# A change to a kernel

A Trainium2 kernel in raw Bass. Each change is traced through the code before it is run; then its result is given, and at the end why.

## The inputs

The reference program's inputs, by name, type and shape:

~~~text
x: float32 [8, 256, 128]
ctx_512: float32 [8, 1601, 64]
L0_xattn_Wk: float32 [128, 128]
L0_xattn_bk: float32 [128]
L0_xattn_Wq: float32 [128, 128]
L0_xattn_bq: float32 [128]
L0_xattn_Wv: float32 [128, 128]
L0_xattn_bv: float32 [128]
L0_xattn_Wck: float32 [64, 128]
L0_xattn_bck: float32 [128]
L0_xattn_Wcq: float32 [128, 128]
L0_xattn_bcq: float32 [128]
L0_xattn_Wcv: float32 [64, 128]
L0_xattn_bcv: float32 [128]
L0_xattn_Wp: float32 [128, 128]
L0_xattn_bp: float32 [128]
L0_ffn_kernel: float32 [128, 128]
L0_ffn_bias: float32 [128]
L0_ffn_a: float32 [128, 16]
L0_ffn_b: float32 [16, 128]
L1_xattn_ln1_g: float32 [128]
L1_xattn_ln1_b: float32 [128]
L1_xattn_ln2_g: float32 [128]
L1_xattn_ln2_b: float32 [128]
L1_xattn_a1_wq: float32 [16, 128, 32]
L1_xattn_a1_wk: float32 [16, 128, 32]
L1_xattn_a1_wv: float32 [16, 128, 32]
L1_xattn_a1_li1_w: float32 [512, 128]
L1_xattn_a1_li1_b: float32 [128]
L1_xattn_a1_lnx_g: float32 [128]
L1_xattn_a1_lnx_b: float32 [128]
L1_xattn_a1_lny_g: float32 [128]
L1_xattn_a1_lny_b: float32 [128]
L1_xattn_a1_ln3_g: float32 [128]
L1_xattn_a1_ln3_b: float32 [128]
L1_xattn_a1_li2_w: float32 [128, 512]
L1_xattn_a1_li2_b: float32 [512]
L1_xattn_a1_li3_w: float32 [512, 128]
L1_xattn_a1_li3_b: float32 [128]
L1_xattn_a2_wq: float32 [16, 128, 32]
L1_xattn_a2_wk: float32 [16, 64, 32]
L1_xattn_a2_wv: float32 [16, 64, 32]
L1_xattn_a2_li1_w: float32 [512, 128]
L1_xattn_a2_li1_b: float32 [128]
L1_xattn_a2_lnx_g: float32 [128]
L1_xattn_a2_lnx_b: float32 [128]
L1_xattn_a2_lny_g: float32 [64]
L1_xattn_a2_lny_b: float32 [64]
L1_xattn_a2_ln3_g: float32 [128]
L1_xattn_a2_ln3_b: float32 [128]
L1_xattn_a2_li2_w: float32 [128, 512]
L1_xattn_a2_li2_b: float32 [512]
L1_xattn_a2_li3_w: float32 [512, 128]
L1_xattn_a2_li3_b: float32 [128]
L1_ffn_W1: float32 [512, 128]
L1_ffn_b1: float32 [512]
L1_ffn_W2: float32 [128, 512]
L1_ffn_b2: float32 [128]
L2_xattn_Wq: float32 [128, 128]
L2_xattn_bq: float32 [128]
L2_xattn_Wk: float32 [64, 128]
L2_xattn_bk: float32 [128]
L2_xattn_Wv: float32 [64, 128]
L2_xattn_bv: float32 [128]
L2_ffn_w_shared_in: float32 [128, 256]
L2_ffn_w_shared_out: float32 [128, 128]
L2_ffn_w1_shared: float32 [128, 256]
L2_ffn_w2: float32 [8, 128, 128]
L2_ffn_w_gate: float32 [128, 8]
L2_ffn_gate_bias: float32 [8]
L3_xattn_Wq: float32 [128, 128]
L3_xattn_Wkv: float32 [256, 64]
L3_xattn_Wo: float32 [128, 128]
L3_ffn_w_gate: float32 [352, 128]
L3_ffn_w_up: float32 [352, 128]
L3_ffn_w_down: float32 [128, 352]
~~~

## The kernel

This version passes the check below. Parts that the changes do not touch are left out, as marked.

~~~python
from contextlib import ExitStack
import numpy as np
import concourse.bass as bass
from concourse import mybir
F32 = mybir.dt.float32
BF16 = mybir.dt.bfloat16
ALU = mybir.AluOpType
ACT = mybir.ActivationFunctionType
AX_X = mybir.AxisListType.X
RMAX = bass.bass_isa.ReduceOp.max
RADD = bass.bass_isa.ReduceOp.add
P = 128
B = 8
S = 256
QT = S // P
NT = B * QT
TOK = B * S
C = 128
CC = 64
LC = 1601
KT = -(-LC // P)
LCP = KT * P
# ... lines 23 to 32 left out
        sb = self.sb
# ... lines 34 to 43 left out
    def sb(self, name, shape, dt=F32, ctx=None):
        self.made += 1
        return (ctx or self.ctx).enter_context(self.nc.sbuf_tensor(f"{name}_{self.made}", shape, dt))
# ... lines 47 to 93 left out
def normalize(nc, k, src, dst, turns=()):
    n, c = NT, C
    with ExitStack() as ctx:
# ... lines 97 to 116 left out
        if turns:
# ... lines 118 to 125 left out
            def _(act):
                for q in range(NT // 4):
                    act.wait_ge(turned, q + 1)
                    for out, g, b in turns:
# ... lines 130 to 230 left out
def self_attention(nc, k, d, w, causal, scale, xq, xk, wq, wk, wv, qb, kb, vb, y):
# ... lines 232 to 236 left out
    plan = [("project", 0)]
    for u in range(4):
        plan.append(("values", u))
    late = []
    for s in range(nb + 2):
        for j in range(hb):
            h = (s - 2) * hb + j
            if j == 1:
                if 1 <= s <= nb:
                    plan.append(("max_turn", s - 1))
                if s < nb - 1:
                    plan.append(("project", s + 1))
            if s >= 2:
                plan.append(("scores", h))
            if s < nb:
                plan.append(("maxima", s * hb + j))
            if late:
                plan.append(late.pop(0))
            if s >= 2 and h >= 1:
                plan.append(("mask", h - 1))
                if h % hb == 0:
                    plan += [("weigh", h // hb - 1), ("take", h // hb - 1)]
                    late = [("turn", h // hb - 1)]
    plan += late + [("mask", H - 1), ("weigh", nb - 1), ("take", nb - 1), ("turn", nb - 1)]
    ring_steps = [s for s in plan if s[0] in ("project", "maxima", "max_turn")]
# ... lines 262 to 264 left out
    with ExitStack() as ctx:
        def sb(name, shape, dt=F32):
            return k.sb(name, shape, dt, ctx)
# ... lines 268 to 271 left out
        pr = sb("probs", [P, 2 * hb, keys])
# ... lines 273 to 282 left out
        s_full, exp_done, masked, pv_done, o_free, y_full, y_free, rden_ready, max_half, q_half, q2_part, y_half, \
            passed = sems(
            nc, ctx, "s_full", "exp_done", "masked", "pv_done", "o_free", "y_full", "y_free", "rden_ready",
# ... lines 286 to 329 left out
        def _(pe):
# ... lines 331 to 333 left out
            with pe.Fori(0, B) as b:
                for step in plan:
# ... lines 336 to 367 left out
                    elif kind == "scores":
# ... lines 369 to 382 left out
                    elif kind == "weigh":
# ... lines 384 to 389 left out
                        if causal:
                            for o, vh, i in heads:
                                pe.matmul(o, v[:, 0, vh], pr[:, i, 0:S], start=True, stop=True)
                            for o, vh, i in heads:
                                ins = pe.matmul(o[:, P:S], v[:, 1, vh], pr[:, i, S:S + P],
                                                start=False, stop=True, skip_group_check=True)
                        else:
                            for o, vh, i in heads:
                                pe.matmul(o, ones_col[:], pr[:, i, 0:S], start=True, stop=True)
                            for o, vh, i in heads:
                                pe.matmul(o, ones_col[:], pr[:, i, S:2 * S], start=False, stop=True,
# ... lines 401 to 408 left out
                        ins.then_inc(pv_done, 1)
                    elif kind == "turn":
# ... lines 411 to 416 left out
        def _(act):
            act.wait_ge(cleared, START + 2)
            with act.Fori(0, B) as b:
                for step in plan:
# ... lines 421 to 434 left out
                    elif kind == "scores":
                        act.wait_ge(s_full, START + H * b + n + 1)
                        act.wait_ge(pv_done, START + nb * b + max(n // hb - 1, 0))
                        act.activation(pr[:, n % (2 * hb), :], k.ps[:, 2 + n % 2, 0:keys], ACT.Exp,
                                       scale=scale).then_inc(exp_done, 1)
        @block.vector
        def _(dve):
# ... lines 442 to 444 left out
            with dve.Fori(0, B) as b:
                for step in plan:
# ... lines 447 to 466 left out
                    elif kind == "mask" and not causal:
                        i = n % (2 * hb)
                        dve.wait_ge(exp_done, START + H * b + n + 1)
                        dve.wait_ge(pv_done, START + nb * b + max(n // hb - 1, 0))
                        dve.tensor_tensor(pm[:, i, 0:P], pr[:, i, 0:P], mask[:, 0:P], ALU.mult).then_inc(masked, 1)
                        dve.tensor_tensor(pm[:, i, P:3 * P], pr[:, i, S:2 * S], mask[:, P:3 * P],
                                          ALU.mult).then_inc(masked, 1)
                    elif kind == "take":
                        dve.wait_ge(pv_done, START + nb * b + n + 1)
                        dve.wait_ge(y_full, START + nb * b + n)
                        dve.tensor_copy(ot[:], obank).then_inc(o_free, 1)
                    elif kind == "turn":
# ... lines 479 to 495 left out
def cross_attention(nc, k, split, nh, d, scale, ctx_t, q_in, wq, wk, wv, y, ctx_tokens=None):
# ... lines 497 to 523 left out
    turns = lambda g: [("q_turn", g)] + ([("k_turn", g, 0), ("k_turn", g, 1)] if split else [])
    nsplit = 7 if split else 5
    npm = 8 * hb
    def schedule():
        out = []
        def block(g, off, lo, hi):
            for s in turns(g):
                out.append((lo - 1, off, s))
            for n in range(npm):
                out.append((lo + (n + 0.5) * (hi - lo) / npm, off, ("maxima", g, n)))
            out.append((hi, off, ("place_max", g)))
            out.append((hi + 1, off, ("max_turn", g)))
        def queries(at, step):
            out.extend((at + 0.25 * n, 1, s) for n, s in enumerate(first))
            out.extend((at + 1 + step * n, 1, ("split", n)) for n in range(nsplit))
# ... lines 539 to 554 left out
    def plan(last, attend, search):
        out = [(-1 + (n + 1) / (nv + 1), 0, ("values", n)) for n in range(nv)]
        for n in range(ns + 1):
            if n < ns:
                out.append((n, 0, ("scores", n)))
            if n >= 1:
                out.append((n + (0.6 if apart else 0.45), 0, ("weigh", n - 1)))
                if n % gps == 0:
                    if apart:
                        out.append((n + 0.85, 0, ("sum", n // gps - 1)))
                    out.append((n + 0.9, 0, ("take", n // gps - 1)))
                    if n < ns:
                        out.append((n + 1.5, 0, ("turn", n // gps - 1)))
        out.append((0.5, -1, ("turn", no - 1)))
        out = sorted(out + schedule(), key=lambda e: e[0])
        return [(off, s) for _, off, s in out if (last, attend, search)[off + 1]]
# ... lines 571 to 578 left out
    offs = [off for off, s in plan(True, True, True) if s in use]
    assert offs == sorted(offs)
    KDT = BF16 if split else F32
    with ExitStack() as ctx:
        def sb(name, shape, dt=F32):
            return k.sb(name, shape, dt, ctx)
        ctx_a, ctx_b = sb("ctx_a", [P, LCP]), sb("ctx_b", [P, LCP])
        v = sb("v_cur", [P, KT, nh * vw])
        pr = sb("probs", [P, 2, 4 * S])
# ... lines 588 to 612 left out
        s_full, s_free, pv_done, o_free, y_full, y_free, rden_ready, y_half, neg_ready, max_placed, q_half, added, \
            summed, passed = sems(
            nc, ctx, "s_full", "s_free", "pv_done", "o_free", "y_full", "y_free", "rden_ready", "y_half",
# ... lines 616 to 632 left out
        def pair(u):
# ... lines 634 to 636 left out
        def iterations(eng, emit):
            emit(-1, plan(False, False, True))
            emit(0, plan(False, True, True))
            with eng.Fori(1, B - 1) as i:
                emit(i, plan(True, True, True))
            emit(B - 1, plan(True, True, False))
            emit(B, plan(True, False, False))
        @block.sync
        def _(sp):
# ... lines 646 to 653 left out
            def load_b(b):
# ... lines 655 to 659 left out
                if wv is None:
                    sp.wait_ge(pv_done, START + b * ns)
# ... lines 662 to 732 left out
        def _(pe):
            def emit(i0, steps):
                for off, step in steps:
# ... lines 736 to 773 left out
                    elif kind == "maxima":
                        n = step[2]
                        j, qt, (lo, hi) = n // 8, n // 4 % 2, CHUNKS[n % 4]
                        wait_others(pe, b, step, *turns(g))
# ... lines 778 to 800 left out
                    elif kind == "values":
# ... lines 802 to 807 left out
                        for i, (t, lo, hi) in enumerate(vuses[g]):
                            c = P * 2 * i if split else BANK * i
                            ins = pe.matmul(pair(g)[:, c:c + hi - lo], tokens[:, P * t:P * t + P], wv[:, lo:hi],
                                            start=True, stop=True)
                        ins.then_inc(s_full, 1)
                    elif kind == "scores":
# ... lines 814 to 821 left out
                        for i, t, h in squares:
                            m = min(P, LC - P * t)
                            o = pair(u)[0:m, S * i:S * i + S]
                            if split:
                                if h % 2 == 0:
                                    o = pair(u)[0:m, S * i:S * i + 2 * S].rearrange("p (j n) -> p j n", n=S)
# ... lines 828 to 834 left out
                    elif kind == "weigh":
# ... lines 836 to 841 left out
                        for i, t, h in squares:
                            m = min(P, LC - P * t)
                            r = pitch * (h % og)
                            ins = pe.matmul(obank[r:r + vw, 0:S], v[0:m, t, vw * h:vw * h + vw],
                                            pr[0:m, g % 2, S * i:S * i + S], start=(t == 0), stop=(t == KT - 1))
                        ins.then_inc(pv_done, 1)
# ... lines 848 to 853 left out
                    elif kind == "turn":
# ... lines 855 to 864 left out
        def _(act):
            def emit(i0, steps):
                for off, step in steps:
# ... lines 868 to 896 left out
                    elif kind == "values":
# ... lines 898 to 900 left out
                        if split:
                            src = pair(g)[:, 0:2 * P * n].rearrange("p (t c) -> p t c", c=2 * P)[:, :, 0:nh * vw]
                            dst = v[:, t:t + n, :]
                        else:
                            src = pair(g)[:, 0:BANK * n].rearrange("p (t c) -> p t c", c=BANK)[:, :, 0:nh * vw]
                            dst = v[:, t:t + n, :]
                        act.activation(dst, src, ACT.Copy).then_inc(s_free, 1)
                    elif kind == "scores":
                        u = nv + g
                        act.wait_ge(s_full, START + nsu * b + u + 1)
                        act.wait_ge(pv_done, START + ns * b + max(g - 1, 0))
# ... lines 912 to 916 left out
                        act.activation(pr[0:m, g % 2, 0:n], pair(u)[0:m, 0:n], ACT.Exp,
# ... lines 918 to 921 left out
        def _(dve):
            def emit(i0, steps):
                for off, step in steps:
# ... lines 925 to 974 left out
                        if n == 0:
                            dve.wait_ge(neg_ready, START + nb * b + max(g - 1, 0))
                        wait_produced(dve, b, step)
                        i = hb * qt + j
                        dve.tensor_reduce(mx[:, g % 2, i, n % 4:n % 4 + 1], ring(step)[:, 0:hi - lo], AX_X,
                                          ALU.max).then_inc(ring_free[use[step] % 2], 1)
                    elif kind == "place_max":
                        wait_consumed(dve, b, ("maxima", g, npm - 1))
                        wait_consumed(dve, b, ("maxima", g, npm - 2))
                        dve.tensor_reduce(negm[:, g, :], mx[:, g % 2, :, :], AX_X, ALU.max,
                                          negate=True).then_inc(neg_ready, 1)
                    elif kind == "weigh" and apart:
                        a, tiles, _ = group(g)
                        m = min(P, LC - P * tiles[-1])
                        dve.wait_ge(s_free, START + nsu * b + nv + g + 1)
                        o, p = acc[0:m, a % 2, :], pr[0:m, g % 2, :]
                        if g % gps == 0:
                            dve.tensor_copy(o, p).then_inc(added, 1)
                        else:
                            dve.wait_ge(added, START + ns * b + g)
                            dve.tensor_tensor(o, o, p, ALU.add).then_inc(added, 1)
                    elif kind == "take":
                        if apart:
                            dve.wait_ge(summed, START + no * b + g + 1)
                        else:
                            dve.wait_ge(pv_done, START + ns * b + gps * (g + 1))
                        dve.wait_ge(y_full, START + no * b + g)
                        dve.tensor_copy(ot[:], obank).then_inc(o_free, 1)
                    elif kind == "turn":
                        dve.wait_ge(y_full, START + no * b + g + 1)
                        yb = ybank[:, 0:S].rearrange("p (q j n) -> p q j n", q=QT, j=og)
                        if apart:
                            sums = ybank[:, S:2 * S].rearrange("p (q j n) -> p q j n", q=QT, j=og)[:, :, :, 0]
                        else:
                            sums = yb[:, :, :, d]
                        dve.reciprocal(rden[:], sums).then_inc(rden_ready, 1)
                        dve.wait_ge(rden_ready, START + no * b + g + 1)
                        for qt in range(QT):
                            o = y[:, bass.ds(QT * b + qt, 1), d * og * g:d * og * (g + 1)]
                            dve.tensor_tensor(
                                o.rearrange("p t (j n) -> p (t j) n", n=d), yb[:, qt, :, 0:d],
                                rden[:, qt, :].rearrange("p (j n) -> p j n", n=1).broadcast_to([P, og, d]),
                                ALU.mult).then_inc(y_half if qt == 0 else y_free, 1)
            dve.memset(q2[:], 0.0).then_inc(cleared, 1)
            dve.memset((q1 if split else qlo_t)[:], 0.0).then_inc(cleared, 1)
            dve.memset(obank, 0.0).then_inc(o_free, 1)
            dve.wait_ge(cleared, START + 2)
            iterations(dve, emit)
CH = -(-LC // 4)
CHUNKS = [(CH * c, min(CH * c + CH, LC)) for c in range(4)]
PIECES = 6
KPIECE = (0, 1, 0, 1, 2, 0)
QPIECE = (0, 0, 1, 1, 0, 2)
PROWS = 8 * PIECES
SROWS = PROWS + 2
GH = 8
GT = 4
NG = B * GT
PER = KT * GT
LEAD = 8
KT_IN = 16 * 2 * PIECES
def split_plan():
    slots = [(-80.0, ("qproj", 0))] + [(-70.0 + c, ("qproj", c)) for c in range(1, 4)]
    steps = [(-90.0, ("ctx", 0)), (-90.0, ("ctx", 1)), (-89.0, ("ones",)), (-74.0, ("qsplit", 0)), (-73.9, ("qsend", 0)),
             (-42.4, ("qsplit", 1)), (-42.3, ("qsend", 1))]
    for b in range(B):
        at = PER * (b - 1)
        if b >= 2:
            steps.append((at - 34, ("ctx", b)))
        slots += [(at - 22.5 + c, ("kproj", b, c)) for c in range(4)]
        steps += [(at - 17 + 2.4 * i, ("ksplit", b, i)) for i in range(4)]
        for a in range(GT):
            send = at - 7 + 8 * a - (1.5 * a + 2 if b == 0 else 0)
            steps += [(send + (0.65 if b else 0.1) * i, ("ksend", b, a, i)) for i in range(2 * PIECES)]
        slots += [(at + 9.5 + s, ("vproj", b, s)) for s in range(5)]
    for n in range(NG):
        lo = KT * (n - 1) - LEAD
        hi = lo + KT
        steps += [(lo + KT * (i + 0.5) / 32, ("max", n, i)) for i in range(32)]
        steps += [(hi, ("place", n)), (hi + 0.1, ("cut", n)), (hi + 4.6, ("negsend", n))]
# ... lines 1055 to 1061 stand in the diff
        plan += turns
        turns = []
# ... lines 1064 to 1079 stand in the diff
        if step[0] == "max":
            if skip:
                skip = False
                continue
            wide = len(ring) % 2 == 0 and step[2] < 31
            step = step + (2 if wide else 1,)
            skip = wide
        if step[0] in ("max", "turn"):
            ring[step] = len(ring)
        out.append(step)
    return out, slot, ring
def split_cross(nc, k, scale, ctx_t, xt, wq, bq, wk, wv, y):
    plan, slot, ring = split_plan()
    maxes = {}
    for s in plan:
        if s[0] == "max":
            maxes.setdefault(s[1], []).append(s)
    with ExitStack() as ctx:
        def sb(name, shape, dt=F32):
            return k.sb(name, shape, dt, ctx)
        ctx_s = sb("ctx_s", [P, 2, LC])
        kf = sb("kf", [P, LC])
        kp = [sb(f"k{i}", [P, LC], BF16) for i in range(3)]
        kt = sb("kt", [P, 2, GH, LC], BF16)
        qf = y.rearrange("p t c -> p (t c)")
# ... lines 1105 to 1111 stand in the diff
        pc = sb("max_pieces", [P, 2, QT, 8], BF16)
        sg = sb("max_rows", [8, 2, S], BF16)
        ring_full, free_pair, free_one, s_full, s_free, pv_done, taken, rden_ready, y_half, placed, cut = sems(
            nc, ctx, "ring_full", "free_pair", "free_one", "s_full", "s_free", "pv_done", "taken", "rden_ready",
            "y_half", "placed", "cut")
        ones_set, ones_in, o_clear, ctx_in0, ctx_in1, q_cut0, q_cut1, q_in0, q_in1, k_cut, neg_in0, neg_in1 = sems(
            nc, ctx, "ones_set", "ones_in", "o_clear", "ctx_in0", "ctx_in1", "q_cut0", "q_cut1", "q_in0", "q_in1",
            "k_cut", "neg_in0", "neg_in1")
        kt_in = [sems(nc, ctx, *[f"kt_in{u}_{a}" for a in range(GT)]) for u in range(2)]
        ring_free, q_cut = (free_pair, free_one), (q_cut0, q_cut1)
        ctx_in, q_in, neg_in = (ctx_in0, ctx_in1), (q_in0, q_in1), (neg_in0, neg_in1)
        QPART = (slice(0, BANK), slice(BANK, TOK))
        def wait(eng, sem, count):
            if count > 0:
                eng.wait_ge(sem, count)
        def spair(step):
            return k.ps[:, 2 * (slot[step] % 2):2 * (slot[step] % 2) + 2, :]
        def wait_filled(eng, step):
            eng.wait_ge(s_full, slot[step] + 1)
        def wait_drained(eng, step):
            eng.wait_ge(s_free, slot[step] + 1)
        def bank(step, i=0):
            return k.ps[:, 4 + i if ring[step] % 2 == 0 else 6, :]
        def freed(step):
            return ring_free[ring[step] % 2]
        def wait_ring_reuse(pe, step):
            wait(pe, freed(step), ring[step] // 2)
        def wait_ring(eng, step):
            eng.wait_ge(ring_full, ring[step] + 1)
        def wait_consumed(eng, *steps):
            for f in range(2):
                of = [ring[s] for s in steps if ring[s] % 2 == f]
                if of:
                    eng.wait_ge(ring_free[f], max(of) // 2 + 1)
        def item(n, i):
            qt, gg, c, j = i // 16, i // 8 % 2, i // 2 % 4, i % 2
            return j, 2 * (n % GT) + gg, S * (n // GT) + P * qt, min(CH * c, LC - CH)
        obank = k.ps[:, 7, 0:S]
        block = ctx.enter_context(nc.Block())
        @block.sync
        def _(sp):
            for step in plan:
                kind = step[0]
                if kind == "ctx":
                    b = step[1]
                    if b >= 2:
                        wait_filled(sp, ("vproj", b - 2, 4))
                    sp.dma_start(ctx_s[0:CC, b % 2, :], ctx_t[b]).then_inc(ctx_in[b % 2], 16)
                elif kind == "ones":
                    sp.wait_ge(ones_set, 2)
                    for j in range(2):
                        for u in range(2):
                            sp.dma_start(kt[CC * j + PROWS:CC * j + SROWS, u, :, :],
                                         kp[2][0:2 * GH, :]).then_inc(ones_in, 16)
                elif kind == "ksend":
                    b, a, i = step[1], step[2], step[3]
                    p, j = sorted(range(PIECES), key=lambda p: KPIECE[p])[i // 2], i % 2
                    if b >= 2 and i == 0:
                        wait_filled(sp, ("scores", PER * (b - 2) + KT * a + KT - 1))
                    sp.wait_ge(k_cut, 4 * b + (1, 3, 4)[KPIECE[p]])
                    rows = slice(CC * j + 16 * a, CC * j + 16 * a + 16)
                    sp.dma_start(kt[CC * j + 8 * p:CC * j + 8 * p + 8, b % 2, 2 * a:2 * a + 2, :],
                                 kp[KPIECE[p]][rows, :]).then_inc(kt_in[b % 2][a], 16)
                elif kind == "negsend":
                    n = step[1]
                    wait_drained(sp, ("neg", n))
                    for j in range(2):
                        sp.dma_start(qs[CC * j + PROWS:CC * j + SROWS, 2 * (n % GT):2 * (n % GT) + 2,
                                        S * (n // GT):S * (n // GT) + S],
                                     sg[4 * j:4 * j + 4, n % 2, :]).then_inc(neg_in[n % 2], 16)
        @block.tensor
        def _(pe):
            for step in plan:
                kind = step[0]
                if kind == "fill":
                    kind, of = step[1], step[1:]
                    pair = spair(of)
                    wait(pe, s_free, slot[of] - 1)
                    if kind == "qproj":
                        c = of[1]
                        pe.matmul(pair[:, 0, :], wq, xt[:, BANK * c:BANK * c + BANK], start=True,
                                  stop=True).then_inc(s_full, 1)
                    elif kind == "kproj":
                        b, c = of[1], of[2]
                        lo, hi = CHUNKS[c]
                        if b == 0 and c == 0:
                            pe.wait_ge(ones_set, 1)
                        pe.wait_ge(ctx_in[b % 2], 16 * (b // 2) + 16)
                        pe.matmul(pair[:, 0, 0:hi - lo], wk[0:R, :], ctx_s[0:R, b % 2, lo:hi], start=True,
                                  stop=True).then_inc(s_full, 1)
                    elif kind == "vproj":
                        b, s = of[1], of[2]
                        for i, t in enumerate(range(3 * s, min(3 * s + 3, KT))):
                            m = min(P, LC - P * t)
                            ins = pe.matmul(pair[0:m, 0, H * 9 * i:H * 9 * i + H * 9],
                                            ctx_s[0:R, b % 2, P * t:P * t + m], wv[0:R, :], start=True, stop=True)
                        ins.then_inc(s_full, 1)
                    elif kind == "neg":
                        n = of[1]
                        pe.wait_ge(cut, 2 * n + 2)
                        for qt in range(QT):
                            ins = pe.transpose(pair[:, 0, :].bitcast(BF16)[0:8, P * qt:P * qt + P],
                                               pc[:, n % 2, qt, :], k.identb[:])
                        ins.then_inc(s_full, 1)
                    else:
                        u = of[1]
                        n, t = u // KT, u % KT
                        b, a = n // GT, n % GT
                        m = min(P, LC - P * t)
                        if t == 0:
                            pe.wait_ge(neg_in[n % 2], 32 * (n // 2) + 32)
                        for jj in range(4):
                            j, g = jj % 2, 2 * a + jj // 2
                            rows = slice(CC * j, CC * j + SROWS)
                            ins = pe.matmul(pair[0:m, j, S * (jj // 2):S * (jj // 2) + S],
                                            kt[rows, b % 2, g, P * t:P * t + m], qs[rows, g, S * b:S * b + S],
                                            start=True, stop=True)
                        ins.then_inc(s_full, 1)
                elif kind == "max":
                    n, i0, count = step[1], step[2], step[3]
                    b, a = n // GT, n % GT
                    if i0 == 0:
                        pe.wait_ge(kt_in[b % 2][a], KT_IN * (b // 2) + KT_IN)
                        pe.wait_ge(q_in[0 if b < 2 else 1], 16 * 2 * PIECES)
                    wait_ring_reuse(pe, step)
                    for i in range(count):
                        j, g, tok, lo = item(n, i0 + i)
                        rows = slice(CC * j, CC * j + PROWS)
                        ins = pe.matmul(bank(step, i)[:, 0:CH], qs[rows, g, tok:tok + P],
                                        kt[rows, b % 2, g, lo:lo + CH], start=True, stop=True)
                    ins.then_inc(ring_full, 1)
                elif kind == "weigh":
                    u = step[1]
                    n, t = u // KT, u % KT
                    b, a = n // GT, n % GT
                    m = min(P, LC - P * t)
                    if t == 0:
                        if a == 0:
                            wait_drained(pe, ("vproj", b, 4))
                        if n == 0:
                            pe.wait_ge(o_clear, 1)
                        wait(pe, taken, n)
                    wait_drained(pe, ("scores", u))
                    for jj in range(4):
# ... lines 1256 to 1262 stand in the diff
                    pe.wait_ge(taken, n + 1)
                    wait_ring_reuse(pe, step)
                    for i in range(QT):
                        ins = pe.transpose(bank(step)[:, P * i:P * i + P], ot[:, P * i:P * i + P], k.ident[:])
                    ins.then_inc(ring_full, 1)
        @block.scalar
        def _(act):
            for step in plan:
                kind = step[0]
                if kind == "drain":
                    kind, of = step[1], step[1:]
                    pair = spair(of)
                    if kind == "qproj":
                        o = qf[:, BANK * of[1]:BANK * of[1] + BANK]
                        wait_filled(act, of)
                        if bq is None:
                            act.activation(o, pair[:, 0, :], ACT.Copy).then_inc(s_free, 1)
                        else:
                            act.activation(o, pair[:, 0, :], ACT.Identity, bias=bq).then_inc(s_free, 1)
                    elif kind == "kproj":
                        b, c = of[1], of[2]
                        lo, hi = CHUNKS[c]
                        wait(act, k_cut, 4 * b)
                        wait_filled(act, of)
                        act.activation(kf[:, lo:hi], pair[:, 0, 0:hi - lo], ACT.Copy).then_inc(s_free, 1)
                    elif kind == "vproj":
                        b, s = of[1], of[2]
                        tiles = range(3 * s, min(3 * s + 3, KT))
                        n, m = len(tiles), min(P, LC - P * tiles[-1])
                        wait(act, pv_done, PER * (b - 1))
                        wait_filled(act, of)
                        act.activation(v[0:m, b % 2, 3 * s:3 * s + n, :].rearrange("p t c -> p (t c)"),
                                       pair[0:m, 0, 0:H * 9 * n], ACT.Copy).then_inc(s_free, 1)
                    elif kind == "neg":
                        n = of[1]
                        wait(act, neg_in[n % 2], 32 * (n // 2))
                        wait_filled(act, of)
                        act.activation(sg[:, n % 2, :], pair[:, 0, :].bitcast(BF16)[0:8, 0:S],
                                       ACT.Copy).then_inc(s_free, 1)
# ... lines 1302 to 1310 stand in the diff
                    for piece, cuts in ((0, 1), (1, 3), (2, 4)):
                        act.wait_ge(q_cut[part], cuts)
                        for p in range(PIECES):
                            if QPIECE[p] == piece:
                                for j in range(2):
                                    act.dma_start(qs[CC * j + 8 * p:CC * j + 8 * p + 8, :, QPART[part]],
                                                  qp[piece][CC * j:CC * j + CC, QPART[part]]).then_inc(q_in[part], 16)
                elif kind == "take":
                    n = step[1]
                    if n >= 1:
                        wait_ring(act, ("turn", n - 1))
                    act.wait_ge(pv_done, KT * (n + 1))
                    act.activation(ot[:], obank, ACT.Copy).then_inc(taken, 1)
        def split_queries(eng, part):
            o, done = QPART[part], q_cut[part]
            wait_drained(eng, ("qproj", 0 if part == 0 else 3))
            eng.tensor_copy(qp[0][:, o], qf[:, o]).then_inc(done, 1)
            eng.wait_ge(done, 1)
            eng.tensor_tensor(qf[:, o], qf[:, o], qp[0][:, o], ALU.subtract).then_inc(done, 1)
            eng.wait_ge(done, 2)
            eng.tensor_copy(qp[1][:, o], qf[:, o]).then_inc(done, 1)
            eng.wait_ge(done, 3)
            eng.tensor_tensor(qp[2][:, o], qf[:, o], qp[1][:, o], ALU.subtract).then_inc(done, 1)
        def split_keys(eng, b, i):
            if i == 0:
                wait_drained(eng, ("kproj", b, 3))
                if b:
                    for a in range(GT):
                        eng.wait_ge(kt_in[(b - 1) % 2][a], KT_IN * ((b - 1) // 2) + KT_IN)
                eng.tensor_copy(kp[0][:], kf[:]).then_inc(k_cut, 1)
            else:
                eng.wait_ge(k_cut, 4 * b + i)
                if i == 1:
                    eng.tensor_tensor(kf[:], kf[:], kp[0][:], ALU.subtract).then_inc(k_cut, 1)
                elif i == 2:
                    eng.tensor_copy(kp[1][:], kf[:]).then_inc(k_cut, 1)
                else:
                    if b == 0:
                        eng.wait_ge(ones_in, 16 * 4)
                    eng.tensor_tensor(kp[2][:], kf[:], kp[1][:], ALU.subtract).then_inc(k_cut, 1)
        @block.vector
        def _(dve):
            dve.memset(obank, 0.0).then_inc(o_clear, 1)
            for step in plan:
                kind = step[0]
                if kind == "qsplit" and step[1] == 0:
                    split_queries(dve, 0)
                elif kind == "ksplit" and step[1] == 0:
                    split_keys(dve, 0, step[2])
                elif kind == "max":
                    n, i0, count = step[1], step[2], step[3]
                    wait(dve, placed, n - 1)
                    wait_ring(dve, step)
                    if count == 2:
                        src = k.ps[:, 4:6, 0:CH]
                    else:
                        src = bank(step)[:, 0:CH].rearrange("p (a n) -> p a n", a=1)
                    dve.tensor_reduce(mx[:, n % 2, i0:i0 + count], src, AX_X, ALU.max).then_inc(freed(step), 1)
                elif kind == "place":
                    n = step[1]
                    wait_consumed(dve, *maxes[n])
                    wait(dve, cut, 2 * (n - 1))
                    dve.tensor_reduce(negm[:, n % 2, :].rearrange("p (q j) -> p q j", j=2),
                                      mx[:, n % 2, :].rearrange("p (q c j) -> p q j c", c=4, j=2), AX_X, ALU.max,
                                      negate=True).then_inc(placed, 1)
                elif kind == "turn":
                    n = step[1]
                    b, a = n // GT, n % GT
                    wait_ring(dve, step)
                    yb = bank(step)[:, 0:S].rearrange("p (q j n) -> p q j n", q=QT, j=4)
                    if n >= 1:
                        dve.wait_ge(y_half, n)
                        wait_consumed(dve, ("turn", n - 1))
                    dve.reciprocal(rden[:], yb[:, :, :, 8]).then_inc(rden_ready, 1)
                    dve.wait_ge(rden_ready, n + 1)
                    for qt in range(QT):
                        o = y[:, QT * b + qt, 32 * a:32 * a + 32].rearrange("p (j n) -> p j n", n=8)
                        r = rden[:, qt, :].rearrange("p (j n) -> p j n", n=1).broadcast_to([P, 4, 8])
                        dve.tensor_tensor(o, yb[:, qt, :, 0:8], r,
                                          ALU.mult).then_inc(y_half if qt == 0 else freed(step), 1)
        @block.gpsimd
        def _(pool):
            pool.memset(ctx_s[CC:R, :, :], 1.0).then_inc(ones_set, 1)
            pool.memset(kp[2][0:2 * GH, :], 1.0).then_inc(ones_set, 1)
            for step in plan:
# ... lines 1396 to 1451 left out
        sb = lambda name, shape: k.sb(name, shape, F32, ctx)
# ... lines 1453 to 1533 left out
def normalize_context(nc, k, ctx_tokens, g_col, b_col, out_t):
    with ExitStack() as ctx:
        sb = lambda name, shape: [k.sb(f"{name}{u}", shape, F32, ctx) for u in range(2)]
# ... lines 1537 to 1543 left out
        last = LC - LCP + P
        block = ctx.enter_context(nc.Block())
        @block.sync
        def _(sp):
            sp.wait_ge(padded, START + 3)
            with sp.Fori(0, B // 2) as i:
                for u in range(2):
# ... lines 1551 to 1554 left out
                    sp.dma_start(c[u][0:last, KT - 1, :], ctx_tokens[b][LCP - P:LC, :]).then_inc(c_in[u], 16)
# ... lines 1556 to 1631 left out
def route(nc, k, logits, w):
    E = 8
    with ExitStack() as ctx:
        sb = lambda name, shape: k.sb(name, shape, F32, ctx)
# ... lines 1636 to 1641 left out
        def _(dve):
# ... lines 1643 to 1650 left out
            for j in range(E):
                if j:
                    steps.append(lambda j=j: dve.tensor_tensor(
                        beat[:, :, 0:j], p[:, :, j:j + 1].broadcast_to([P, NT, j]), p[:, :, 0:j], ALU.is_gt))
                if j < E - 1:
                    steps.append(lambda j=j: dve.tensor_tensor(
                        beat[:, :, j + 1:E], p[:, :, j:j + 1].broadcast_to([P, NT, E - 1 - j]), p[:, :, j + 1:E],
                        ALU.is_ge))
                steps.append(lambda j=j: dve.memset(beat[:, :, j:j + 1], 0.0))
                steps.append(lambda: dve.tensor_tensor(rank[:], rank[:], beat[:], ALU.add))
            steps.append(lambda: dve.scalar_tensor_tensor(out=w, in0=rank[:], scalar=2.0, in1=p[:], op0=ALU.is_lt,
# ... lines 1662 to 1668 left out
        def _(act):
            act.wait_ge(dve_step, 2)
            act.activation(p[:], p[:], ACT.Exp).then_inc(exped, 1)
# ... lines 1672 to 1701 left out
def layer0(nc, k, a, xn):
    with ExitStack() as c0:
        sb = lambda name, shape, dt=F32: k.sb(name, shape, dt, c0)
# ... lines 1705 to 1725 left out
        at = sb("xa_t", [16, TOK])
# ... lines 1727 to 1730 left out
        linear_channels(nc, k, [(wa[:], xt, at, None, 16)], ACT.Copy)
        linear_tokens(nc, k, C, [(tile_of(xt), wf[:]), (tile_of(at), wb[:])], bf[:], **residual(k))
def mha_end(nc, k, a, p, x, y, xn, xt, big, xo):
    with ExitStack() as ctx:
        sb = lambda name, shape: k.sb(name, shape, F32, ctx)
# ... lines 1736 to 1755 left out
        sb = lambda name, shape, dt=F32: k.sb(name, shape, dt, c0)
# ... lines 1757 to 1799 left out
        sb = lambda name, shape, dt=F32: k.sb(name, shape, dt, c0)
# ... lines 1801 to 1814 left out
        sb = lambda name, shape, dt=F32: k.sb(name, shape, dt, c0)
# ... lines 1816 to 1825 left out
        sb = lambda name, shape, dt=F32: k.sb(name, shape, dt, c0)
# ... lines 1827 to 1843 left out
        sb = lambda name, shape, dt=F32: k.sb(name, shape, dt, c0)
# ... lines 1845 to 1852 left out
        sb = lambda name, shape, dt=F32: k.sb(name, shape, dt, c0)
# ... lines 1854 to 1949 left out
~~~

## The check

Each version is built for the chip and then run in the instruction-level simulator with its race detector on. The run must end, and the outputs must be finite and agree with the reference within bounds. A version can fail by a data race, a semaphore race, a deadlock, NaN or inf, wrong values, a read of memory that it has not written, or a refusal by the build. The simulator fills memory that was never written with NaN and refuses most reads of bytes that still belong to an earlier tile. The race detector takes semaphore waits and drains, with what follows from them, as order. Queue order serves between TensorE's matmuls and transposes, except in the row-tile case below; on another engine it does not order a compute instruction's write after an earlier compute instruction's read, whatever the distance. It also counts as data races, when nothing orders them, two engines on one PSUM bank and 32-partition quadrant, reads included; two matmuls from different row tiles of one tiling mode into one bank and quadrant; and two Pool instructions in which different Q7 cores both read or both write the same 16 partitions, the cores being counted from each operand's start partition. A wait on an engine's compute instruction covers its earlier compute instructions. Most reads of SBUF or PSUM bytes last written under another tensor's name are refused, padding included.

## Change 1, to the kernel above

~~~diff
--- before.py
+++ after.py
@@ -1055,7 +1055,7 @@
         slots.append((hi + 4.5, ("neg", n)))
     slots = sorted(slots + [(u, ("scores", u)) for u in range(NG * KT)], key=lambda e: e[0])
     steps.sort(key=lambda e: e[0])
-    plan, turns = [], []
+    plan, turns, held = [], [], []
     for i, (_, step) in enumerate(slots):
         until = slots[i + 1][0] - 1 if i + 1 < len(slots) else 1e9
         plan.append(("fill",) + step)
@@ -1064,16 +1064,19 @@
         while steps and steps[0][0] < until:
             plan.append(steps.pop(0)[1])
         if i >= 2 and slots[i - 2][1][0] == "scores":
-            u = slots[i - 2][1][1]
-            plan.append(("weigh", u))
-            if u % KT == KT - 1:
-                turns = [("turn", u // KT)]
+            held.append(slots[i - 2][1][1])
+            if len(held) == 2 or held[-1] % KT == KT - 1:
+                plan += [("weigh", u) for u in held]
+                if held[-1] % KT == KT - 1:
+                    turns = [("turn", held[-1] // KT)]
+                held = []
         if i:
             plan.append(("drain",) + slots[i - 1][1])
         if turns:
             plan.append(("take", turns[0][1]))
     last = NG * KT - 1
-    plan += [("weigh", last - 1), ("drain", "scores", last), ("weigh", last), ("take", NG - 1), ("turn", NG - 1)]
+    plan += [("weigh", u) for u in held + [last - 1]]
+    plan += [("drain", "scores", last), ("weigh", last), ("take", NG - 1), ("turn", NG - 1)]
     slot = {step: i for i, (_, step) in enumerate(slots)}
     out, ring, skip = [], {}, False
     for step in plan:
@@ -1105,7 +1108,7 @@
         qp = [sb(f"q{i}", [P, TOK], BF16) for i in range(3)]
         qs = sb("qs", [P, GH, TOK], BF16)
         v = sb("v_cur", [P, 2, KT, H * 9])
-        pr = sb("probs", [P, 3, 4 * S])
+        pr = sb("probs", [P, 4, 4 * S])
         ot = sb("ot", [P, S])
         rden = sb("rden", [P, QT, 4])
         mx, negm = sb("mx", [P, 2, 32]), sb("negm", [P, 2, 8])
@@ -1256,7 +1259,7 @@
                         j, h = jj % 2, 4 * a + jj
                         at = 2 * S * j + S * (jj // 2)
                         ins = pe.matmul(obank[32 * jj:32 * jj + 9, :], v[0:m, b % 2, t, 9 * h:9 * h + 9],
-                                        pr[0:m, u % 3, at:at + S], start=(t == 0), stop=(t == KT - 1))
+                                        pr[0:m, u % 4, at:at + S], start=(t == 0), stop=(t == KT - 1))
                     ins.then_inc(pv_done, 1)
                 elif kind == "turn":
                     n = step[1]
@@ -1302,9 +1305,9 @@
                     else:
                         u = of[1]
                         m = min(P, LC - P * (u % KT))
-                        wait(act, pv_done, u - 2)
+                        wait(act, pv_done, u - 3)
                         wait_filled(act, of)
-                        act.activation(pr[0:m, u % 3, :], pair[0:m].rearrange("p a n -> p (a n)"), ACT.Exp,
+                        act.activation(pr[0:m, u % 4, :], pair[0:m].rearrange("p a n -> p (a n)"), ACT.Exp,
                                        scale=scale).then_inc(s_free, 1)
                 elif kind == "qsend":
                     part = step[1]
~~~

### Trace

1. Diff, in order.
 - Hunk 1 adds a list `held` to the planner.
 - Hunk 2 emits "weigh" steps two at a time, or at once at the end of a group, and changes the closing tail. It touches plan order only.
 - Hunk 3 grows `pr` from 3 to 4 slots of 4*S F32.
 - Hunk 4 makes the PE read `pr[0:m, u % 4, ...]`.
 - Hunk 5 makes the exponential write `pr[0:m, u % 4, :]` and wait for `pv_done` at u - 3 instead of u - 2.

2. Constants: LC=1601, KT=13, GT=4, NG=32, PER=52, scores u = 0..415. In each group of 13 the weighs pair as t=(0,1),(2,3),...,(10,11), with t=12 alone. Since `held[-1] % KT == KT - 1` flushes at t=12, `held` is empty when the next group begins, so no pair spans two groups and `turns` never has to hold two entries.

3. First trips. Call the slot of u=0 s0. At iteration s0+2 `held`=[0], so nothing is emitted. At slot(1)+2, `held`=[0,1] and weighs 0 and 1 go out, followed by the drain of the previous slot. Is any weigh lost when `slots[i - 2]` is a neg or vproj slot? The branch is skipped and `held` survives to the next iteration that takes it. Every score but the last two is appended exactly once.

4. The tail. Which slots are last? The last neg has n=31: lo=382, hi=395, position 399.5. The last vproj is at 312+13.5=325.5. So the final slots are scores 413, 414, 415. At the final iteration `slots[i-2]` is 413. Group 31 starts at 403, so 413 has t=10. Pair (411,412) has t=8,9 and was flushed before, hence `held`=[413]. The tail is `held + [last - 1]` = [413, 414], then drain 415, weigh 415, take 31, turn 31. Drain 414 was appended in the final iteration, ahead of weigh 414. All 416 weighs appear once, in ascending order.

5. Buffer reuse in `pr`. The exponential for u writes slot u % 4, last read by weigh u-4. `wait(act, pv_done, u - 3)` requires u-3 completed weighs, that is 0..u-4, because each weigh increments once at its last matmul.
 - u=3 waits for 0 and is skipped; slot 3 is fresh.
 - u=4 waits for 1: weigh 0 has read slot 0.
 - u=200 waits for 197: weigh 196 (slot 0) is done.
 - u=415 waits for 412: weigh 411 (slot 3) is done.
 A write of u=4 after the write of u=0 is ordered too, through weigh 0, which itself waited for `s_free`. The count matches the new depth exactly.

6. Read after write. Weigh u keeps `wait_drained(pe, ("scores", u))`, which is `s_free` at slot+1. The paired second weigh goes through the same code with its own u. Rows: t=12 has m=1601-1536=65, used alike by the exponential (`m = min(P, LC - P * (u % KT))`) and by the matmul. No NaN row of the new fourth slot is read: rows 65..127 of a t=12 tile stay outside `0:m`, and a t<12 use writes all 128 rows first.

7. Deadlock: can Act need a weigh that PE holds behind something needing Act? Act's drain of u at slot s needs weigh u-4. That weigh is emitted at the latest together with u-3, at iteration slot(u-3)+2 <= s-1. Until then PE has passed fill s-1, whose `wait(pe, s_free, slot[of] - 1)` needs drains through slot s-3 only. Drain s is not among them. The weigh's own drained wait concerns slots <= i-2, which fill i already required. With non-score slots in between, the distance only grows.
 Had the depth stayed at three, drain u would have needed weigh u-3, which can be emitted together with u-2 at iteration s, after fill s; that fill needs only drains through s-2. The extra slot leaves more slack.

8. Other waits on `pv_done`.
 - Take n waits for 13*(n+1). The flush at t=12 puts weigh 13n+12 in the same iteration as before, and take follows it.
 - Vproj b waits for 52*(b-1). Its first slot is at 52*(b-1)+9.5, while weigh 52*(b-1)-1 ends its group and is emitted two slots after its score, so it is well ahead. For b=1 the wait is 0. For b=7 it is 312, with vproj near 321.5.
 The next group's first weigh waits for `taken` at n. Take n-1 lies earlier in the plan than the delayed weigh 13n, and its own wait for turn n-2 is met by a turn long past. `o_clear` is untouched.

9. Turn timing. `turns` is set only with the t=12 weigh, in the same iteration as in the old code, and is consumed after the next fill. The relative order of max and turn steps is therefore unchanged, so the `ring` numbers and the wide/skip pairing stay the same. Is `obank` overwritten before take? Weigh of t=0 for group n is now one score later than before, still behind `wait(pe, taken, n)`.

10. PSUM. Weighs write bank 7 at quadrants 32*jj, all from operands starting at row 0, in ascending u, with `start` at t=0. Two weighs back to back in one bank are accumulations in TensorE order. The Trainium skill's PSUM page says matmuls land in issue order and that a non-first matmul adds where the bits are set. Other PE work between uses other banks: pairs in 0..3, ring in 4..6. Act reads bank 7 only in take, after `pv_done`, and PE re-enters after `taken`. No two engines meet there.

11. Hidden orders that the earlier weigh gave? `v[b % 2]` is guarded by step 8, `kt` by `wait_filled` on scores, `ctx_s` by vproj fills, and `ot` by the turn's `ring_full`. None rests on where a weigh stood. Part of the Pool body is not printed; it cannot be judged here.

12. Space: growth is 4*256*4 = 4096 bytes per partition. Printed tiles of `split_cross`, with H=16 from h = 4*a+jj: ctx_s 12808, kf 6404, kp 9606, kt 51232, qp 12288, qs 32768, v 14976, pr 16384, ot 1024, sg 1024, small ones about 416; together 158930 bytes. The SBUF page gives about 208 KiB usable, 212992 bytes, which leaves about 54000 for the outer tiles. xt and y take 8192 each. The other live tiles are not printed, so the total stays open; a refusal would need nearly 38000 bytes more.

13. Operands: `pr` stays F32 in SBUF, read as a moving operand of 256 columns, legal as before; indices 0..3 fit the new shape.

14. Weighing: plan completeness, buffer distance, progress and bank use all close. The riskiest new access is the exponential's write to `pr[:, u % 4]` against the delayed weigh u-4, closed by `wait(act, pv_done, u - 3)`. What remains is the unprinted SBUF total. The forecast is a pass.

Verdict before the run: it passes the check (chance of passing: 90 in 100).

### Result

The version passed the check. It also gave the right result on a Trainium2 chip.

## Why change 1 passed

A near version deadlocked:

~~~text
DeadlockException: Deadlock detected!
simulate(): machine quiescent with 6 timeline(s) still parked — deadlock:
  The program has branches, so an instruction said to be still to come may never run.
  Core 0: ACT is stuck at I-10184 (Activation, kernel.py:1326): pv_done (Sem142) is 415 and must be >= 416. Everything found on this core that adds to it has run; PE I-8505 (Matmult, kernel.py:1261) is the last in program order.
[cut]
~~~

From that version to this one:

~~~diff
--- before.py
+++ after.py
@@ -1076,5 +1076,5 @@
             plan.append(("take", turns[0][1]))
     last = NG * KT - 1
-    plan += [("weigh", u) for u in held or [last - 1]]
+    plan += [("weigh", u) for u in held + [last - 1]]
     plan += [("drain", "scores", last), ("weigh", last), ("take", NG - 1), ("turn", NG - 1)]
     slot = {step: i for i, (_, step) in enumerate(slots)}
~~~

Pairing the weighs delays them, so two things could break: the tail of the plan, and the reuse of `pr`.

In the last planner iteration `slots[i - 2]` is scores 413, with t=10. Pair (411, 412) is already out, so `held` is [413]. Weigh 414 exists only if the tail adds it, and `held + [last - 1]` does. The planner then emits all 416 weighs.

The near version's `held or [last - 1]` yields only [413]. `pv_done` then ends at 415, while the last take runs `act.wait_ge(pv_done, KT * (n + 1))` with n=31, which is 416. The message prints exactly these two values and says every PE instruction that adds to `pv_done` has run. It does not name the missing weigh; the planner lines show that it is 414.

The buffer holds by a count in the code. The exponential for u writes slot `u % 4`, last read by weigh u-4, and `wait(act, pv_done, u - 3)` asks for weighs 0 to u-4. Weigh u-4 is planned no later than iteration s-1, where s is the slot of u. The fill there needs drains only through s-3, so PE does not depend on drain s.

The trace in hindsight. Step 4 decided it, by finding `held`=[413] and counting 416 weighs; steps 5 and 7 closed buffer reuse and progress. Recounted: 413-403=10, 13*32=416, the `pr` growth of 4096 bytes and the printed tiles' 158930 bytes all agree. Step 12 left the SBUF total open because the outer tiles are not printed, and took H=16 from the index range; the successful build settles that the space suffices. Step 11 could not judge the unprinted part of the Pool body; the simulator pass shows that its race detector reported nothing there. The correct result on a chip is a separate run. The depth-three variant in step 7 was not run.

To carry over. When a software-pipelined plan begins to emit its steps in batches, work out what the batch list holds at the last iteration and check that the tail emits every remaining step once against the final semaphore count. Then match the buffer depth and its wait to the longer delay.
